# A change to a kernel

A Trainium2 kernel in raw Bass. Each change is traced through the code before it is run; then its result is given, and at the end why.

## The inputs

From the reference program:

~~~python
kernel_name = 'mk_flamingo_gated_d4_seqx_r8_7597c8'
~~~

The reference program's inputs, by name, type and shape:

~~~text
x: float32 [8, 256, 128]
ctx_2048: float32 [8, 64, 256]
mask_BxS2_if0: int32 [8, 64]
mask_BxS2_ik0: int32 [8, 64]
g_xattn: float32 [4]
g_ffn: float32 [4]
L0_xattn_W_in: float32 [128, 128]
L0_xattn_b_in: float32 [128]
L0_xattn_g_res: float32 [128]
L0_xattn_g_init: float32 [256]
L0_ffn_gate_w: float32 [128, 8]
L0_ffn_gate_b: float32 [8]
L0_ffn_w1: float32 [8, 128, 256]
L0_ffn_b1: float32 [8, 256]
L0_ffn_w2: float32 [8, 128, 256]
L0_ffn_b2: float32 [8, 256]
L0_ffn_wg: float32 [8, 256, 256]
L0_ffn_bg: float32 [8, 256]
L0_ffn_w3: float32 [8, 256, 128]
L0_ffn_b3: float32 [8, 128]
L1_xattn_w_qkv: float32 [384, 128]
L1_xattn_w_proj: float32 [128, 128]
L1_xattn_b_proj: float32 [128]
L1_ffn_in_proj_w: float32 [384, 128]
L1_ffn_in_proj_b: float32 [384]
L1_ffn_out_w: float32 [128, 128]
L1_ffn_out_b: float32 [128]
L1_ffn_ln1_g: float32 [128]
L1_ffn_ln1_b: float32 [128]
L1_ffn_router_w: float32 [8, 128]
L1_ffn_router_b: float32 [8]
L1_ffn_w1: float32 [8, 128, 128]
L1_ffn_b1: float32 [8, 128]
L1_ffn_w2: float32 [8, 128, 128]
L1_ffn_b2: float32 [8, 128]
L1_ffn_ln2_g: float32 [128]
L1_ffn_ln2_b: float32 [128]
L2_xattn_b: float32 [1]
L2_ffn_w_router: float32 [8, 128]
L2_ffn_w_gate: float32 [256, 128]
L2_ffn_w_down: float32 [8, 128, 256]
L3_xattn_Wq: float32 [128, 1024]
L3_xattn_Wkv: float32 [256, 2048]
L3_xattn_null_kv: float32 [2, 64]
L3_xattn_Wout: float32 [1024, 128]
L3_xattn_ln_scale: float32 [128]
L3_xattn_ln_bias: float32 [128]
L3_ffn_Wr: float32 [128, 8]
L3_ffn_W1: float32 [8, 128, 512]
L3_ffn_W2: float32 [8, 512, 128]
~~~

## The kernel

This version passes the check below. Parts that the changes do not touch are left out, as marked.

~~~python
import math
from contextlib import ExitStack
import concourse.bass as bass
from concourse import mybir
F32 = mybir.dt.float32
I32 = mybir.dt.int32
BF16 = mybir.dt.bfloat16
ALU = mybir.AluOpType
ACT = mybir.ActivationFunctionType
AX = mybir.AxisListType
P = 128
B, S, D = 8, 256, 128
NT = B * S // P
SC, DC = 64, 256
E = 8
GROUP = 4
NG = NT // GROUP
CHUNK = GROUP * P
# ... lines 19 to 26 left out
        self.tensor, self.size, self.at = tensor, size, 0
    def take(self, n):
        a = self.at
        self.at += n
        assert self.at <= self.size, (self.at, self.size)
        return self.tensor[:, a:a + n]
class Core:
    def __init__(self, nc, ctx, d):
        self.nc, self.ctx, self.d = nc, ctx, d
        self.psum = ctx.enter_context(nc.psum_tensor("psum", [P, 8, 512], F32))
        self.bank = [self.psum[:, i, :] for i in range(8)]
        self.X = self.sb("X", [P, NT, D])
        self.XN = self.sb("XN", [P, NT, D])
        self.XT = self.sb("XT", [P, NT * P])
        self.stats = self.sb("stats", [P, NT, 6])
        self.moments = self.sb("moments", [P, NT, 2])
        self.veps = self.sb("veps", [P, NT])
        self.rstd = self.sb("rstd", [P, NT])
        self.gates = self.sb("gates", [P, 8])
        self.scratch_tensor = self.sb("scratch", [P, 12544])
        self.C = self.sb("C", [P, 4, DC])
        self.CT = self.sb("CT", [P, 2, B * SC])
        self.C2 = self.sb("C2", [P, B, DC])
        self.norms = self.turns = 0
        self.stats_done, self.moments_done = self.sem("stats_done"), self.sem("moments_done")
        self.veps_done, self.rstd_done = self.sem("veps_done"), self.sem("rstd_done")
        self.normed, self.transposed = self.sem("normed"), self.sem("transposed")
        self.turned_done = self.sem("turned_done")
# ... lines 55 to 66 left out
    def sb(self, name, shape, dt=F32):
        return self.ctx.enter_context(self.nc.sbuf_tensor(name, shape, dt))
# ... lines 69 to 72 left out
        self.sem, self.n = c.sem(name), 0
    def link(self, eng, ins):
        eng.wait_ge(self.sem, self.step(ins))
# ... lines 76 to 79 left out
class Norm:
    def __init__(self, c, src, dst, mul=1.0, add=EPS, turned=None):
        self.c, self.src, self.dst, self.mul, self.add = c, src, dst, mul, add
        self.tiles_before, self.groups_before = NT * c.norms, NG * c.norms
        c.norms += 1
        self.at = 0
        self.turn = Turn(c, dst, turned, c.normed, GROUP, self.tiles_before) if turned is not None else None
    def stats(self, v, g, ready=None):
        c = self.c
        assert g == self.at
        self.at += 1
        for j in range(GROUP * g, GROUP * g + GROUP):
            if ready is not None:
                v.wait_ge(ready, j + 1)
            v.bn_stats(c.stats[:, j, :], self.src[:, j, :]).then_inc(c.stats_done, 1)
        for j in range(GROUP * g, GROUP * g + GROUP):
            v.wait_ge(c.stats_done, self.tiles_before + j + 1)
            v.bn_aggr(c.moments[:, j, :], c.stats[:, j, :]).then_inc(c.moments_done, 1)
    def normalize(self, v, g):
        c = self.c
        v.wait_ge(c.rstd_done, self.groups_before + g + 1)
        for j in range(GROUP * g, GROUP * g + GROUP):
            v.tensor_scalar(self.dst[:, j, :], self.src[:, j, :], c.moments[:, j, 0:1],
                            c.rstd[:, j:j + 1], ALU.subtract, ALU.mult).then_inc(c.normed, 1)
    def add_to(self, v, g, scale, sums, done):
        c = self.c
        v.wait_ge(c.rstd_done, self.groups_before + g + 1)
        tiles = range(GROUP * g, GROUP * g + GROUP)
        for j in tiles:
            v.scalar_tensor_tensor(self.dst[:, j, :], self.src[:, j, :], c.moments[:, j, 0:1], scale,
                                   ALU.subtract, ALU.mult).then_inc(c.normed, 1)
        for j in tiles:
            v.wait_ge(c.normed, self.tiles_before + j + 1)
            last = v.scalar_tensor_tensor(sums[:, j, :], self.dst[:, j, :], c.rstd[:, j:j + 1], sums[:, j, :],
                                          ALU.mult, ALU.add)
        last.then_inc(done, 1)
    def dve(self, v, ready=None):
        done = 0
        for g in range(self.at, NG):
            self.stats(v, g, ready)
            if g:
                self.normalize(v, done)
                done += 1
        for g in range(done, NG):
            self.normalize(v, g)
# ... lines 125 to 139 stand in the diff
        self.turn.act(a)
class Turn:
    def __init__(self, c, src, dst, ready, per_group, base=0, banks=(6, 7)):
        self.c, self.src, self.dst, self.ready, self.per_group = c, src, dst, ready, per_group
        self.base, self.banks, self.before = base, banks, NG * c.turns
        c.turns += 1
# ... lines 146 to 166 stand in the diff
    def wait(self, eng, step):
        eng.wait_ge(self.sem, self.at[step])
class Load:
    def __init__(self, c, name):
        self.sem, self.parts, self.issued = c.sem(name + "_loaded"), [], False
    def add(self, dst, src):
        self.parts.append((dst, src))
        return self
    def issue(self, eng):
# ... lines 176 to 178 left out
        for dst, src in self.parts:
            eng.dma_start(dst, src).then_inc(self.sem, 16)
    def wait(self, eng):
        eng.wait_ge(self.sem, 16 * len(self.parts))
class Constants:
    def __init__(self, c):
        self.c = c
# ... lines 186 to 192 stand in the diff
        c.expert_m8 = c.sb("expert_m8", [P, E])
        c.column = c.sb("column", [P, S])
        c.row64 = c.sb("row64", [P, 1])
        c.head16 = c.sb("head16", [P, 8])
        c.parity = c.sb("parity", [P, 8])
        c.tile8 = c.sb("tile8", [P, NT])
        c.spread8 = c.sb("spread8", [E, P])
        c.decay = c.sb("decay", [P, P])
        c.decayT = c.sb("decayT", [P, P])
        self.own = c.pool_chain
        c.constants_done = c.sem("constants_done")
    def pool(self, g):
        c, own = self.c, self.own
        def select(t, pattern, base, mult, op=ALU.is_ge, fill=0.0):
            own.link(g, g.affine_select(out=t, in_=t, compare_op=op, fill=fill, base=base,
                                        pattern=pattern, channel_multiplier=mult))
        own.link(g, g.memset(c.ident[:], 0.0))
        select(c.ident[:], [[-1, P]], 0, 1, ALU.not_equal, 1.0)
        g.memset(c.minus_half[:], -0.5)
        g.memset(c.decay[:], DECAY)
        own.link(g, g.memset(c.ones[:], 1.0))
        own.link(g, g.memset(c.before[:], 1.0))
        select(c.before[:], [[1, P]], -1, -1)
# ... lines 216 to 224 stand in the diff
        own.link(g, g.memset(c.tile8[:], 1.0))
        select(c.tile8[:], [[-E, NT]], 0, 1)
        select(c.tile8[:], [[E, NT]], E - 1, -1)
        own.link(g, g.memset(c.spread8[:], 0.0))
        select(c.spread8[:, :].rearrange("e (j f) -> e j f", f=E), [[0, NT], [1, E]], 0, -1, ALU.not_equal, 1.0)
        par = c.parity[:, :].rearrange("p (k a) -> p k a", a=2)
        own.link(g, g.memset(c.parity[:], 0.0))
        g.memset(par[0:64, :, 0], 1.0)
        own.link(g, g.memset(par[64:128, :, 1], 1.0))
        own.link(g, g.iota(c.expert_m8[:], pattern=[[1, E]], base=-E, channel_multiplier=0,
               allow_small_or_imprecise_dtypes=True))
        own.link(g, g.iota(c.column[:], pattern=[[1, S]], base=0, channel_multiplier=0,
               allow_small_or_imprecise_dtypes=True))
        own.link(g, g.iota(c.row64[0:64, :], pattern=[[0, 1]], base=0, channel_multiplier=1,
               allow_small_or_imprecise_dtypes=True))
        g.iota(c.row64[64:128, :], pattern=[[0, 1]], base=0, channel_multiplier=1,
               allow_small_or_imprecise_dtypes=True).then_inc(c.constants_done, 1)
class DepoolStage:
    def __init__(self, c):
        self.c = c
        sc, d = c.scratch(), c.d
        self.norm = Norm(c, c.X, c.XN, 1.0 + EPS, EPS * EPS, c.XT)
        self.WinT = c.sb("WinT", [P, D])
        self.Wg = c.sb("Wg", [P, D])
        self.g_res = c.sb("g_res", [P, 1])
        self.b_in = c.sb("b_in", [1, D])
        self.lens = c.sb("lens", [P, 4], I32)
        self.small = c.sb("a_small", [P, 7, 4])
        self.g_init = sc.take(D)
# ... lines 254 to 264 stand in the diff
                     .add(self.g_res[:], d["L0_xattn_g_res"])
                     .add(self.WinT[:], d["L0_xattn_W_in"])
# ... lines 267 to 290 stand in the diff
        own.link(v, v.tensor_tensor(sm[:, 3, :], sm[:, 1, :], sm[:, 2, :], ALU.add))
# ... lines 292 to 298 stand in the diff
                                        c.bank[4 + k][:, :], 1.0, None, ALU.min))
# ... lines 300 to 326 stand in the diff
        a.activation(c.gates[:], c.gates_in[:], ACT.Tanh).then_inc(c.gates_done, 1)
        self.load.wait(a)
        for k in range(4):
            if k:
# ... lines 331 to 346 stand in the diff
        for a in range(4):
            last = t.matmul(c.bank[5][:, a * D:(a + 1) * D], c.ones[0:1, :], self.b_in[0:1, :], start=False,
                            stop=(a == 3))
        last.then_inc(self.from_pe.sem, 1)
# ... lines 351 to 373 stand in the diff
        self.c = c
        self.small = c.sb("routing_small", [P, 16, NT])
        self.wide = c.sb("routing_wide", [P, 8, NT, E])
    def rows(self, k):
        return self.small[:, k, :]
    def table(self, k):
        return self.wide[:, k, :, :]
    def first(self, v, own, values, biggest, onehot, index):
# ... lines 382 to 387 left out
        own.link(v, v.tensor_tensor(onehot, place, bc(index[:, :, None], shape), ALU.is_equal))
    def hide(self, v, own, values, onehot, left):
        own.link(v, v.scalar_tensor_tensor(left, onehot, -3.0e38, values, ALU.mult, ALU.add))
class Router:
# ... lines 392 to 394 left out
    def pe(self, t, weights):
        c = self.c
        for j in range(NT):
            last = t.matmul(c.bank[0][:, j * E:(j + 1) * E], c.XT[:, j * P:(j + 1) * P], weights,
                            start=True, stop=True)
        last.then_inc(c.logits_done, 1)
# ... lines 401 to 404 left out
        c, own, shape = self.c, self.c.dve_chain, (P, NT, E)
# ... lines 406 to 411 left out
    def act(self, a, values):
        a.wait_ge(self.c.shift_done, self.n)
        a.activation(values, values, ACT.Exp).then_inc(self.c.exp_done, 1)
class ExpertBias:
    def __init__(self, c, table, bias, arena):
        self.c, self.table, self.bias = c, table, bias
        self.turned = arena.take(P)
        self.rows = arena.take(NT * D).rearrange("p (j d) -> p j d", j=NT)
        self.before, self.products_before = 2 * c.spreads, NG * c.spreads
# ... lines 421 to 424 left out
    def spread_act(self, a):
        c = self.c
        a.wait_ge(c.rows_turned, self.before + 1)
        for j in range(NT):
            last = a.activation(self.rows[:, j, :], c.bank[5][:, 0:D], ACT.Copy, scale=c.tile8[:, j:j + 1])
        last.then_inc(c.rows_copied, 1)
    def pe(self, t):
        c = self.c
        t.transpose(c.bank[4][:, 0:P], self.table.rearrange("p j e -> p (j e)"), c.ident[:]) \
            .then_inc(c.rows_turned, 1)
        t.wait_ge(c.rows_copied, self.before + 2)
        for q in range(NG):
            t.matmul(c.bank[q][:, :], self.turned, self.rows[:, GROUP * q:GROUP * q + GROUP, :]
                     .rearrange("p j d -> p (j d)"), start=True, stop=True).then_inc(c.bias_products, 1)
    def act(self, a):
        c = self.c
        a.wait_ge(c.rows_turned, self.before + 2)
        a.activation(self.turned, c.bank[4][:, 0:P], ACT.Copy).then_inc(c.rows_copied, 1)
    def dve(self, v, rows, done):
        c = self.c
        for q in range(NG):
            v.wait_ge(c.bias_products, self.products_before + q + 1)
            j = GROUP * q
            v.tensor_tensor(rows[:, j:j + GROUP, :], rows[:, j:j + GROUP, :],
                            c.bank[q][:, :].rearrange("p (j d) -> p j d", d=D), ALU.add).then_inc(done, 1)
class SortedPairStage:
# ... lines 451 to 453 left out
    BLOCKS = (2 * B * S + E * (SLOTS - 1)) // SLOTS
    TILES = BLOCKS * HALVES
# ... lines 456 to 458 left out
    def __init__(self, c):
        self.c = c
        sc, d = c.scratch(), c.d
        self.norm = Norm(c, c.X, c.XN, 1.0, EPS, c.XT)
# ... lines 463 to 466 left out
        self.all_added = NG + NT
# ... lines 468 to 481 left out
        early.at = R * 1280
# ... lines 483 to 487 left out
        self.rows = sc.take(R * self.SLOTS).rearrange("p (u i d) -> p u i d", u=R, i=self.HALVES)
# ... lines 489 to 495 left out
        self.row = c.sb("b_row", [P, 1])
# ... lines 497 to 510 left out
        self.own, self.own_pool = c.dve_chain, c.pool_chain
# ... lines 512 to 523 left out
    def dve(self, v):
        c, s, own, r = self.c, self.s, self.own, self.c.routing
# ... lines 526 to 529 left out
        logits, left, one, two, chosen, totals, running = (r.table(k) for k in range(7))
        m1, m2, idx, gap, w1, w2, zeros = (r.rows(k) for k in range(7))
# ... lines 532 to 541 left out
        count, blocks, ends, starts, none = (self.counts[:, k, :] for k in range(5))
# ... lines 543 to 549 left out
        hit = (P, self.BLOCKS, E)
# ... lines 551 to 568 left out
        v.tensor_tensor(self.tile_hot, bc(c.column[:, None, 0:T], (P, n_all, T)), bc(high[:, :, None], (P, n_all, T)),
                        ALU.is_equal).then_inc(self.routed.sem, 1)
        for q in range(4):
            at = slice(8 * q, 8 * q + 8)
            v.tensor_tensor(self.place_hot[:, at, :], bc(self.place16[:, None, :], (P, 8, P)),
                            bc(low[:, at][:, :, None], (P, 8, P)), ALU.is_equal).then_inc(self.routed.sem, 1)
# ... lines 575 to 579 left out
        code, pad, back, at = (self.codes[:, k, :] for k in range(4))
# ... lines 581 to 617 left out
        def take(n):
            u = n % self.RING
            v.wait_ge(s["result"], n + 1)
            if n >= self.RING:
                v.wait_ge(self.scattered[u], 16 * self.HALVES * (n // self.RING))
            v.tensor_copy(self.outs[:, u, :, :].rearrange("p i d -> p (i d)"), c.bank[7][:, 0:self.SLOTS]) \
                .then_inc(s["out"], 1)
# ... lines 625 to 630 left out
        for g in range(NG):
            v.wait_ge(self.loaded[g], 64 * self.uses(g) + 32)
            v.wait_ge(s["added"], NG + GROUP * g)
# ... lines 634 to 636 left out
            for i in range(GROUP):
                j = GROUP * g + i
                v.wait_ge(own.sem, own.n - GROUP + i + 1)
                v.scalar_tensor_tensor(c.X[:, j, :], self.results[:, 1, j, :], w2[:, j:j + 1], c.X[:, j, :],
                                       ALU.mult, ALU.add).then_inc(s["added"], 1)
            if self.next is not None:
                v.wait_ge(s["added"], NG + GROUP * (g + 1))
                self.next.norm.stats(v, g)
    def pool(self, g):
        c, s, own = self.c, self.s, self.own_pool
        own.link(g, g.iota(self.code16[:, :, :].rearrange("p (i j) t -> p i j t", i=2),
                           pattern=[[NT, 2], [1, NT], [0, self.TILES]], base=1, channel_multiplier=0,
# ... lines 649 to 657 left out
        if self.next is not None:
            g.wait_ge(self.before.s["added"], self.before.all_added)
# ... lines 660 to 712 left out
    def act(self, a):
# ... lines 714 to 721 left out
        def take_rows(n):
# ... lines 723 to 725 left out
            a.activation(self.xt[:, n % 2, :], c.bank[6][:, 0:self.SLOTS], ACT.Copy).then_inc(s["xt"], 1)
# ... lines 727 to 752 left out
    def pe(self, t):
# ... lines 754 to 757 left out
        self.norm.turn.wait(t, NG)
# ... lines 759 to 770 left out
        def turn(n):
# ... lines 772 to 825 left out
class HeadsStage:
# ... lines 827 to 831 left out
        self.c, self.all_added = c, NT
        sc, d = c.scratch(), c.d
        self.norm = Norm(c, c.X, c.XN, 1.0, EPS, c.XT)
# ... lines 835 to 840 left out
        more = sc.take(4 * 512)
# ... lines 842 to 866 left out
        for first, count in ((0, 3), (3, 2), (5, 1)):
# ... lines 868 to 872 left out
        c, s, own = self.c, self.s, self.c.pool_chain
# ... lines 874 to 884 left out
        c, s, own = self.c, self.s, self.c.pool_chain
# ... lines 886 to 908 left out
    def pe(self, t):
# ... lines 910 to 912 left out
        bank = c.bank
        bank16 = [bank[k].bitcast(BF16) for k in range(8)]
        def project(b, i):
            self.norm.turn.wait(t, b // 2 + 1)
            if b >= 2:
                t.wait_ge(s["added"], 2 * (b - 1))
            elif b == 1:
                self.norm.turn.wait(t, NG)
# ... lines 921 to 923 left out
        def turn(rows, i, k, out):
# ... lines 925 to 998 left out
        def values(b, j):
            if j == 0:
                if b:
                    t.wait_ge(s["added"], 2 * b)
# ... lines 1003 to 1030 left out
        def project_out(b):
# ... lines 1032 to 1035 left out
            last.then_inc(s["product"], 1)
# ... lines 1037 to 1074 left out
    def act(self, a):
        c, s = self.c, self.s
        self.norm.act(a)
        bank = c.bank
        a.wait_ge(s["ones_set"], 1)
        def split(b):
            for i in range(2):
# ... lines 1082 to 1086 left out
                a.activation(self.rest[:, 1, 16 * i:16 * i + 16, :], rows[1], ACT.Copy).then_inc(s["split"], 1)
                a.activation(self.v_rows(b % 2, i)[:, :, 0:8], rows[2], ACT.Copy).then_inc(s["split"], 1)
# ... lines 1089 to 1104 left out
        def copy_out(b):
            a.wait_ge(s["o_t"], b + 1)
            a.activation(self.OT, bank[6][:, 0:S], ACT.Copy).then_inc(s["o_turned"], 1)
# ... lines 1108 to 1133 left out
    def dve(self, v):
        c, s = self.c, self.s
        self.norm.dve(v)
        bank, own = c.bank, c.dve_chain
# ... lines 1138 to 1150 left out
        def next_stats(b):
            if b % 2 and self.next is not None:
                v.wait_ge(s["added"], 2 * b + 2)
# ... lines 1154 to 1203 left out
        def add(b):
            v.wait_ge(s["product"], b + 1)
            v.wait_ge(s["values"], 1)
            for i in range(2):
                j = 2 * b + i
                v.scalar_tensor_tensor(c.X[:, j, :], bank[6][:, S + i * P:S + (i + 1) * P],
                                       c.gates[:, 1:2], c.X[:, j, :], ALU.mult, ALU.add).then_inc(s["added"], 1)
# ... lines 1211 to 1236 left out
class AcrossStage:
# ... lines 1238 to 1241 left out
        self.c, self.all_added = c, NG
        sc, d = c.scratch(), c.d
        self.norm = Norm(c, c.X, c.XN, 1.0, EPS, c.XT)
# ... lines 1245 to 1272 left out
        self.own = c.dve_chain
# ... lines 1274 to 1292 left out
    def pool(self, g):
# ... lines 1294 to 1296 left out
        self.norm.turn.wait(g, NG)
# ... lines 1298 to 1321 left out
        own = c.pool_chain
# ... lines 1323 to 1325 left out
    def dve(self, v):
        c, s, own, r = self.c, self.s, self.own, self.c.routing
# ... lines 1328 to 1382 left out
        for q in range(NG):
            v.wait_ge(s["out"], q + 1)
            tiles = c.XN[:, GROUP * q:GROUP * q + GROUP, :]
# ... lines 1386 to 1392 left out
        logits, left, one, two = (r.table(k) for k in range(4))
# ... lines 1394 to 1401 left out
        v.tensor_tensor(one, bc(c.expert_m8[:, None, :], shape), bc(i1[:, :, None], shape), ALU.is_equal) \
            .then_inc(s["pick"], 1)
        v.wait_ge(s["pick"], 1)
# ... lines 1405 to 1417 left out
        for q in range(NG):
            self.ln2.add_to(v, q, self.affine[:, 2, :], c.X, s["added"])
            if self.next is not None:
                v.wait_ge(s["added"], q + 1)
                self.next.norm.stats(v, q)
    def scale_shift(self, v, norm, k, done):
        for q in range(NG):
            tiles = self.c.XN[:, GROUP * q:GROUP * q + GROUP, :]
# ... lines 1426 to 1430 left out
    def act(self, a):
        c, s = self.c, self.s
        self.norm.act(a)
        for n in range(8, 16):
            a.wait_ge(s["qkv"], n + 1)
            a.activation(self.qkv[:, n, :], c.bank[n % 4][:, 0:3 * D], ACT.Copy).then_inc(s["copied"], 1)
        for m in range(2):
            a.wait_ge(s["shifted"], m + 1)
            a.activation(self.score[:, m], self.score[:, m], ACT.Exp, scale=self.SCALE).then_inc(s["exp"], 1)
        for q in range(NG):
            a.wait_ge(s["reduced"], 8 + 2 * q + 2)
            a.activation(c.XT[:, q * CHUNK:(q + 1) * CHUNK], c.bank[4 + q][:, :], ACT.Copy) \
                .then_inc(s["copied"], 1)
        self.h_turn.act(a)
        self.bias_sum.spread_act(a)
        self.router.act(a, c.routing.table(0))
        self.bias_sum.act(a)
        for n in range(E * NG):
            if n >= 2:
                a.wait_ge(s["result"], n - 1)
            a.wait_ge(s["hidden"], n + 1)
            a.activation(self.hidden[:, n % 2, :], c.bank[4 + n % 2][:, :], ACT.Gelu,
                         bias=self.b1[:, n // NG:n // NG + 1]).then_inc(s["gelu"], 1)
    def pe(self, t):
# ... lines 1455 to 1457 left out
        self.norm.turn.wait(t, NG)
# ... lines 1459 to 1495 left out
        t.wait_ge(s["pick"], 1)
# ... lines 1497 to 1517 left out
class MaskedStage:
# ... lines 1519 to 1521 left out
        self.c, self.all_added = c, NT
        sc, d = c.scratch(), c.d
        self.norm = Norm(c, c.X, c.XN, 1.0, EPS, c.XT)
# ... lines 1525 to 1539 left out
        self.own, self.own_pool = c.dve_chain, c.pool_chain
# ... lines 1541 to 1544 left out
    def pool(self, g):
        if self.helped is not None:
            g.wait_ge(self.before.s["added"], self.before.all_added)
            self.helped.zero_others(g, self.helped.kv_keys)
        self.norm.pool(g)
    def prepare(self, g):
        c, s, own = self.c, self.s, self.own_pool
# ... lines 1552 to 1562 left out
            g.tensor_copy(self.vals[:, b, :, 16], c.parity[:]).then_inc(s["operands"], 1)
    def dve(self, v):
        c, s, own = self.c, self.s, self.own
# ... lines 1566 to 1595 left out
        def add(j, divided):
            v.wait_ge(own.sem, divided)
            v.tensor_tensor(c.X[:, j, :], c.X[:, j, :], self.part, ALU.add).then_inc(s["added"], 1)
            if j % GROUP == GROUP - 1 and self.next is not None:
                v.wait_ge(s["added"], j + 1)
# ... lines 1601 to 1625 left out
    def act(self, a):
        c, s = self.c, self.s
        self.norm.act(a)
        def exponentials(j):
            a.wait_ge(s["shifted"], j + 1)
            a.activation(self.prob[:, j % 3, :], self.prob[:, j % 3, :], ACT.Exp).then_inc(s["exp"], 1)
        exponentials(0)
        for j in range(NT):
            u = j % 2
            if j + 1 < NT:
                exponentials(j + 1)
            a.wait_ge(s["p_t"], j + 1)
            if j >= 2:
                a.wait_ge(s["av"], j - 1)
            a.activation(self.probT[:, u, :], c.bank[2 + u][:, :], ACT.Copy).then_inc(s["p_turned"], 1)
            if self.helped is not None:
                self.helped.keys_act(a, j)
    def pe(self, t):
        c, s = self.c, self.s
        self.norm.pe(t)
        self.norm.turn.wait(t, NG)
# ... lines 1647 to 1653 left out
        def turn(j):
# ... lines 1655 to 1662 left out
        def values(j):
            u = j % 2
            t.wait_ge(s["p_turned"], j + 1)
            if j >= 2:
                t.wait_ge(s["added"], j - 1)
# ... lines 1668 to 1690 left out
        self.own = c.dve_chain
    def pe(self, t, chosen):
        c = self.c
        t.matmul(c.bank[1][:, 0:NT * E], c.before[:], chosen, start=True, stop=True)
        t.matmul(c.bank[2][:, 0:NT * E], c.ones[:], chosen, start=True, stop=True).then_inc(c.ranks_counted, 1)
    def dve(self, v, ranks, totals, running, zeros):
        c, own = self.c, self.own
        own.link(v, v.memset(zeros, 0.0))
        v.wait_ge(c.ranks_counted, self.nth)
        own.link(v, v.tensor_copy(totals, c.bank[2][:, 0:NT * E].rearrange("p (j e) -> p j e", e=E)))
        for e in range(E):
            last = v.tensor_tensor_scan(running[:, :, e], totals[:, :, e], zeros, 0.0, ALU.add, ALU.add)
        own.link(v, last)
        own.link(v, v.tensor_tensor(running, running, totals, ALU.subtract))
        own.link(v, v.tensor_tensor(ranks, c.bank[1][:, 0:NT * E].rearrange("p (j e) -> p j e", e=E), running,
                                    ALU.add))
class CapacityStage:
    CAPACITY = math.ceil(B * S / E * 1.25)
    def __init__(self, c):
        self.c, self.all_added = c, NT * E
        sc, d = c.scratch(), c.d
        self.norm = Norm(c, c.X, c.XN, 1.0, EPS, c.XT)
# ... lines 1713 to 1718 left out
        self.own = c.dve_chain
# ... lines 1720 to 1722 left out
    def dve(self, v):
        c, s, own, r = self.c, self.s, self.own, self.c.routing
        self.norm.dve(v)
        shape = (P, NT, E)
        prob, left, one, two, chosen, ranks, totals, running = (r.table(k) for k in range(8))
        m1, m2, i1, i2, zeros, total = (r.rows(k) for k in range(6))
# ... lines 1729 to 1744 left out
        v.tensor_scalar(one, one, c.gates[:, 6:7], None, ALU.mult).then_inc(s["combine"], 1)
        v.wait_ge(s["combine"], 1)
        n = 0
        for q in range(NT // 2):
            v.wait_ge(s["result"], q + 1)
            for e in range(E):
                for i in range(2):
                    j = 2 * q + i
                    if e:
                        v.wait_ge(s["added"], n - 1)
                    bank = c.bank[4 - 4 * (q % 2) + 2 * i + e // 4]
                    v.scalar_tensor_tensor(c.X[:, j, :], bank[:, (e % 4) * D:(e % 4 + 1) * D],
                                           one[:, j, e:e + 1], c.X[:, j, :], ALU.mult, ALU.add) \
                        .then_inc(s["added"], 1)
                    n += 1
            if q % 2 and self.next is not None:
                v.wait_ge(s["added"], n)
                self.next.norm.stats(v, q // 2)
    def pool(self, g):
        self.norm.pool(g)
        if self.next is not None:
            g.wait_ge(self.before.s["added"], self.before.all_added)
            self.next.prepare(g)
    def act(self, a):
        c, s = self.c, self.s
        self.norm.act(a)
        self.router.act(a, c.routing.table(0))
        for n in range(2 * NG):
            k, q = n % 2, n // 2
            a.wait_ge(s["hidden_in"], n + 1)
            a.activation(self.hidden[:, k, q * CHUNK:(q + 1) * CHUNK], c.bank[4 + n % 4][:, :], ACT.Silu) \
                .then_inc(s["hidden"], 1)
    def pe(self, t):
# ... lines 1778 to 1780 left out
        self.norm.turn.wait(t, NG)
        self.router.pe(t, self.router_w[:])
        for n in range(2 * NG):
# ... lines 1784 to 1786 left out
            t.matmul(c.bank[4 + n % 4][:, :], self.w_gate[:, k * P:(k + 1) * P],
                     c.XT[:, q * CHUNK:(q + 1) * CHUNK], start=True, stop=True).then_inc(s["hidden_in"], 1)
        t.wait_ge(s["hidden"], 2 * NG)
        for q in range(NT // 2):
# ... lines 1791 to 1794 left out
            if q >= 2:
                t.wait_ge(s["added"], 2 * E * (q - 1))
# ... lines 1797 to 1805 left out
class NullStage:
# ... lines 1807 to 1809 left out
        self.c, self.all_added = c, NG
        sc, d = c.scratch(), c.d
        ar = Arena(c.arena_tensor, 10240)
        self.norm = Norm(c, c.X, c.XN, 1.0, EPS, c.XT)
# ... lines 1814 to 1830 left out
        self.sums = ar.take(3 * 16).rearrange("p (u h) -> p u h", u=3)
# ... lines 1832 to 1837 left out
        self.own, self.zeros = c.dve_chain, 0
# ... lines 1839 to 1842 left out
    def prepare(self, g):
# ... lines 1844 to 1847 left out
        g.wait_ge(s["zeroed"], self.zeros)
# ... lines 1849 to 1855 left out
    def zero_others(self, g, kv):
        for half in range(2):
# ... lines 1858 to 1860 left out
            g.wait_ge(self.s["zeroed"], self.zeros)
# ... lines 1862 to 1896 left out
    def pool(self, g):
        c, s = self.c, self.s
        self.norm.pool(g)
        shift = self.affine[:, 1, :]
        c.pool_chain.link(g, g.tensor_scalar(shift, shift, c.gates[:, 3:4], None, ALU.mult))
        self.norm.wait_normed(g, NT)
        for j in range(NT):
            g.wait_ge(s["summed"], 2 * (j + 1))
            main = self.prob[:, j % 3, 0:1024].rearrange("p (h k) -> p h k", h=16)
            g.tensor_tensor(main, main, bc(self.sums[:, j % 3, :][:, :, None], (P, 16, 64)), ALU.mult) \
                .then_inc(s["divided"], 1)
            g.tensor_tensor(self.prob[:, j % 3, 1024:1040], self.prob[:, j % 3, 1024:1040],
                            self.sums[:, j % 3, :], ALU.mult).then_inc(s["divided"], 1)
            if j % 2 and j < 2 * NG:
                tiles = c.X[:, GROUP * (j // 2):GROUP * (j // 2) + GROUP, :]
                c.pool_chain.link(g, g.tensor_tensor(tiles, tiles, bc(shift[:, None, :], (P, GROUP, D)), ALU.add))
        self.post.pool(g)
    def pe(self, t):
        c, s, bank = self.c, self.s, self.c.bank
        self.load.wait(t)
        t.wait_ge(self.before.s["added"], self.before.all_added)
# ... lines 1918 to 1957 left out
        self.norm.turn.wait(t, NG)
# ... lines 1959 to 1970 left out
        def turn(j):
# ... lines 1972 to 2002 left out
    def act(self, a):
        c, s, bank = self.c, self.s, self.c.bank
        a.wait_ge(s["nulls"], 1)
        a.activation(self.null_keys, bank[0][:, 0:16], ACT.Copy, scale=self.SCALE).then_inc(s["nulls_copied"], 1)
        a.activation(self.null_vals, bank[1][0:16, 0:D], ACT.Copy).then_inc(s["nulls_copied"], 1)
        def take_half(n):
# ... lines 2009 to 2011 left out
            a.activation(self.kv[0:64, n % 4, :, 0, :], bank[2 + n % 2][0:64, :].rearrange("p (b n) -> p b n", b=B),
                         ACT.Copy).then_inc(s["kv_even"], 1)
        def take_fold(n):
            a.wait_ge(s["folded"], 16 + 2 * n + 1)
            a.activation(self.vals[:, 0:4, n, :], bank[4 + 2 * (n % 2)][:, :].rearrange("p (b n) -> p b n", b=4),
                         ACT.Copy).then_inc(s["copied_a"], 1)
# ... lines 2018 to 2038 left out
        def copy_result(j):
            a.wait_ge(s["out"], j + 1)
            a.activation(c.XN[:, j, :], bank[4 + j % 2][:, 256:256 + D], ACT.Copy).then_inc(s["out_copied"], 1)
# ... lines 2042 to 2048 left out
    def dve(self, v):
        c, s, own, bank = self.c, self.s, self.own, self.c.bank
# ... lines 2051 to 2109 left out
        for q in range(NG):
            self.post.add_to(v, q, self.affine[:, 0, :], c.X, s["added"])
            if self.next is not None:
                v.wait_ge(s["added"], q + 1)
                self.next.norm.stats(v, q)
class DispatchStage:
    CAPACITY = math.ceil(B * S * 1.0 / E)
    SLOTS = E * CAPACITY
    TILES = CAPACITY // P
    def __init__(self, c):
        self.c, self.all_added = c, NT
        sc, d = c.scratch(), c.d
        assert self.CAPACITY == self.TILES * P
        self.norm = Norm(c, c.X, c.XN, 1.0, EPS, c.XT)
# ... lines 2124 to 2132 left out
        self.rows = sc.take(NT * D).rearrange("p (j d) -> p j d", j=NT)
# ... lines 2134 to 2137 left out
        self.own = c.dve_chain
# ... lines 2139 to 2149 left out
    def pool(self, g):
        c, s = self.c, self.s
        self.norm.pool(g)
        g.wait_ge(s["slots"], 1)
        g.wait_ge(s["cleared"], 16 * NT)
        for j in range(NT):
            g.indirect_dma_start(self.taken, bass.IndirectOffsetOnAxis(ap=self.scatter_at[:, j:j + 1], axis=0),
                                 c.XN[:, j, :], None, bounds_check=self.SLOTS - 1, oob_is_err=False) \
                .then_inc(s["scattered"], 16)
        g.wait_ge(s["stored"], 16 * E)
        for j in range(NT):
            g.indirect_dma_start(self.rows[:, j, :], None, self.given,
                                 bass.IndirectOffsetOnAxis(ap=self.gather_at[:, j:j + 1], axis=0),
                                 bounds_check=self.SLOTS - 1, oob_is_err=False) \
                .then_inc(self.gathered[j // GROUP], 16)
# ... lines 2165 to 2176 left out
    def dve(self, v):
        c, s, own, r = self.c, self.s, self.own, self.c.routing
        self.norm.dve(v)
        shape = (P, NT, E)
        prob, tmp, one, chosen_at, ranks, totals, running = (r.table(k) for k in range(7))
        m1, i1, zeros, rank, kept, slot, weight = (r.rows(k) for k in range(7))
# ... lines 2183 to 2204 left out
        for j in range(NT):
            v.wait_ge(self.gathered[j // GROUP], c.gathered_before[j // GROUP] + 16 * GROUP)
            v.scalar_tensor_tensor(c.X[:, j, :], self.rows[:, j, :], weight[:, j:j + 1], c.X[:, j, :],
                                   ALU.mult, ALU.add).then_inc(s["added"], 1)
    def act(self, a):
        c, s = self.c, self.s
        self.norm.act(a)
        self.router.act(a, c.routing.table(0))
        self.slot_turn.act(a)
        def copy(e):
            a.wait_ge(s["result"], e + 1)
            a.activation(self.results[:, self.TILES * e:self.TILES * (e + 1), :].rearrange("p j d -> p (j d)"),
                         c.bank[4 + e % 2][:, 0:self.TILES * D], ACT.Copy).then_inc(s["copied"], 1)
        for e in range(E):
            a.wait_ge(s["hidden_in"], 2 * e + 1)
            if e >= 2:
                a.wait_ge(s["result"], e - 1)
            a.activation(self.hidden[:, e % 2, 0:2, :].rearrange("p k n -> p (k n)"),
                         c.bank[2 * (e % 2)][:, :], ACT.Relu).then_inc(s["hidden_a"], 1)
            if e:
                copy(e - 1)
        copy(E - 1)
    def pe(self, t):
# ... lines 2228 to 2230 left out
        self.norm.turn.wait(t, NG)
# ... lines 2232 to 2266 left out
def build(nc, d, out):
    with ExitStack() as ctx:
# ... lines 2269 to 2298 left out
        def _(sp):
# ... lines 2300 to 2308 left out
            for st in dispatch:
                st.clear(sp)
                if st.before is not None:
                    sp.wait_ge(st.before.before.s["result"], NT // 2)
                    sp.wait_ge(st.before.s["kv"], 16)
                st.expert_load.issue(sp)
                st.sync(sp)
            for g in range(NG):
                last = stages[-1]
                sp.wait_ge(last.s["added"], last.all_added * (g + 1) // NG)
# ... lines 2319 to 2333 left out
        def _(v):
            x_load.wait(v)
            v.wait_ge(c.gates_done, 1)
            for n, st in enumerate(stages):
                if n:
                    v.wait_ge(stages[n - 1].s["added"], stages[n - 1].all_added)
                st.dve(v)
        @block.tensor
        def _(t):
            for st in stages:
                if st.before is not None:
                    t.wait_ge(st.before.s["added"], st.before.all_added)
# ... lines 2346 to 2391 left out
~~~

## The check

Each version is built for the chip and then run in the instruction-level simulator with its race detector on. The run must end, and the outputs must be finite and agree with the reference within bounds. A version can fail by a data race, a semaphore race, a deadlock, NaN or inf, wrong values, a read of memory that it has not written, or a refusal by the build. The simulator fills memory that was never written with NaN and refuses most reads of bytes that still belong to an earlier tile.

## Change 1, to the kernel above

~~~diff
--- before.py
+++ after.py
@@ -125,15 +125,17 @@
     def wait_normed(self, eng, tiles):
         eng.wait_ge(self.c.normed, self.tiles_before + tiles)
     def pool(self, g_):
+        for g in range(NG):
+            self.pool_group(g_, g)
+    def pool_group(self, g_, g):
         c = self.c
-        for g in range(NG):
-            a, b = GROUP * g, GROUP * g + GROUP
-            g_.wait_ge(c.moments_done, self.tiles_before + b)
-            g_.tensor_scalar(c.veps[:, a:b], c.moments[:, a:b, 1], self.mul, self.add,
-                             ALU.mult, ALU.add).then_inc(c.veps_done, 1)
-            g_.wait_ge(c.veps_done, self.groups_before + g + 1)
-            g_.tensor_tensor(c.rstd[:, a:b], c.veps[:, a:b], c.minus_half[:, a:b],
-                             ALU.pow).then_inc(c.rstd_done, 1)
+        a, b = GROUP * g, GROUP * g + GROUP
+        g_.wait_ge(c.moments_done, self.tiles_before + b)
+        g_.tensor_scalar(c.veps[:, a:b], c.moments[:, a:b, 1], self.mul, self.add,
+                         ALU.mult, ALU.add).then_inc(c.veps_done, 1)
+        g_.wait_ge(c.veps_done, self.groups_before + g + 1)
+        g_.tensor_tensor(c.rstd[:, a:b], c.veps[:, a:b], c.minus_half[:, a:b],
+                         ALU.pow).then_inc(c.rstd_done, 1)
     def pe(self, t):
         self.turn.pe(t)
     def act(self, a):
@@ -146,21 +148,25 @@
     def wait(self, eng, groups):
         eng.wait_ge(self.c.turned_done, self.before + groups)
     def pe(self, t):
+        for g in range(NG):
+            self.pe_group(t, g)
+    def pe_group(self, t, g):
         c = self.c
+        t.wait_ge(self.ready, self.base + self.per_group * (g + 1))
+        if g >= 2:
+            self.wait(t, g - 1)
+        for i in range(GROUP):
+            last = t.transpose(c.bank[self.banks[g % 2]][:, i * P:(i + 1) * P],
+                               self.src[:, GROUP * g + i, :], c.ident[:])
+        last.then_inc(c.transposed, 1)
+    def act(self, a):
         for g in range(NG):
-            t.wait_ge(self.ready, self.base + self.per_group * (g + 1))
-            if g >= 2:
-                self.wait(t, g - 1)
-            for i in range(GROUP):
-                last = t.transpose(c.bank[self.banks[g % 2]][:, i * P:(i + 1) * P],
-                                   self.src[:, GROUP * g + i, :], c.ident[:])
-            last.then_inc(c.transposed, 1)
-    def act(self, a):
+            self.act_group(a, g)
+    def act_group(self, a, g):
         c = self.c
-        for g in range(NG):
-            a.wait_ge(c.transposed, self.before + g + 1)
-            a.activation(self.dst[:, g * CHUNK:(g + 1) * CHUNK], c.bank[self.banks[g % 2]][:, :],
-                         ACT.Copy).then_inc(c.turned_done, 1)
+        a.wait_ge(c.transposed, self.before + g + 1)
+        a.activation(self.dst[:, g * CHUNK:(g + 1) * CHUNK], c.bank[self.banks[g % 2]][:, :],
+                     ACT.Copy).then_inc(c.turned_done, 1)
 class Steps:
     def __init__(self, c, name, steps):
         self.sem, self.at = c.sem(name), {n: i + 1 for i, n in enumerate(steps.split())}
@@ -186,7 +192,7 @@
         c.ident = c.sb("ident", [P, P])
         c.ident16 = c.sb("ident16", [P, P], BF16)
         c.ones = c.sb("ones", [P, P])
-        c.half_ones = c.sb("half_ones", [P, P])
+        c.half_ones16 = c.sb("half_ones16", [P, P], BF16)
         c.half_upto = c.sb("half_upto", [P, P])
         c.before = c.sb("before", [P, P])
         c.minus_half = c.sb("minus_half", [P, NT])
@@ -216,9 +222,9 @@
         own.link(g, g.memset(c.half_upto[:], 1.0))
         select(c.half_upto[:], [[1, P]], 0, -1)
         own.link(g, g.memset(c.half_upto[0:64, 64:128], 0.0))
-        own.link(g, g.memset(c.half_ones[:], 1.0))
-        own.link(g, g.memset(c.half_ones[0:64, 64:128], 0.0))
-        own.link(g, g.memset(c.half_ones[64:128, 0:64], 0.0))
+        own.link(g, g.memset(c.half_ones16[:], 1.0))
+        own.link(g, g.memset(c.half_ones16[0:64, 64:128], 0.0))
+        own.link(g, g.memset(c.half_ones16[64:128, 0:64], 0.0))
         own.link(g, g.memset(c.head16[:], 1.0))
         select(c.head16[:], [[-16, 8]], 0, 1)
         select(c.head16[:], [[16, 8]], 15, -1)
@@ -254,11 +260,11 @@
         self.square = sc.take(DC)
         self.hp = sc.take(4 * D).rearrange("p (a d) -> p a d", a=4)
         self.states = sc.take(4 * D).rearrange("p (a d) -> p a d", a=4)
-        self.hit = sc.take(4 * S).rearrange("p (a t) -> p a t", a=4)
+        self.hit = sc.take(2 * S).bitcast(BF16).rearrange("p (a t) -> p a t", a=4)
         self.count = sc.take(4 * S).rearrange("p (a t) -> p a t", a=4)
         self.zeros = sc.take(S)
         self.pick = sc.take(4 * S).rearrange("p (a t) -> p a t", a=4)
-        self.all_added = NT
+        self.all_added = NG
         self.load = (Load(c, "a").add(c.C[:], d["ctx_pairs"])
                      .add(self.lens[:], d["patch_lens"])
                      .add(self.g_init, d["L0_xattn_g_init"][0:D].partition_broadcast(P))
@@ -267,24 +273,25 @@
                      .add(self.b_in[:], d["L0_xattn_b_in"][None, :]))
         self.own = c.dve_chain
         self.s = c.signals("a", "product added")
-        self.from_dve = Steps(c, "a_from_dve", "lengths patch0 patch1 patch2 patch3 hit0 hit1 hit2 hit3 picks")
+        self.from_dve = Steps(c, "a_from_dve", "lengths hit0 hit1 hit2 hit3 patch0 patch1 patch2 patch3 picks")
         self.from_act = Steps(c, "a_from_act", "square0 square1 square2 square3 states")
         self.from_pool = Steps(c, "a_from_pool", "patch_eps patch_rstd")
         self.from_pe = Steps(c, "a_from_pe", "ends scanned counted")
     def dve(self, v):
-        c, s, own, sm = self.c, self.s, self.own, self.small
+        c, s, own, sm, norm = self.c, self.s, self.own, self.small, self.norm
+        norm.stats(v, 0)
+        norm.stats(v, 1)
         v.wait_ge(c.constants_done, 1)
         own.link(v, v.tensor_scalar(c.decayT[:], c.ident[:], KEEP, None, ALU.mult))
         own.link(v, v.tensor_tensor_scan(c.decayT[:], c.decay[:], c.decayT[:], 0.0, ALU.mult, ALU.add))
         own.link(v, v.memset(c.decayT[0:64, 64:128], 0.0))
+        own.link(v, v.memset(self.zeros, 0.0))
         self.load.wait(v)
         own.link(v, v.tensor_copy(sm[:, 0, :], self.lens[:]))
         v.tensor_scalar(self.Wg[:], self.WinT[:], self.g_res[:, 0:1], None, ALU.mult) \
             .then_inc(self.from_dve.sem, 1)
-        self.from_pool.wait(v, "patch_rstd")
-        for a in range(4):
-            v.scalar_tensor_tensor(self.hp[:, a, :], c.C[:, a, 0:D], sm[:, 6, a:a + 1], self.g_init,
-                                   ALU.mult, ALU.mult).then_inc(self.from_dve.sem, 1)
+        norm.normalize(v, 0)
+        norm.stats(v, 2)
         self.from_pe.wait(v, "ends")
         own.link(v, v.tensor_scalar(sm[:, 1, :], c.bank[4][:, 0:4], -1.0, None, ALU.add))
         own.link(v, v.tensor_scalar(sm[:, 2, :], sm[:, 1, :], 0.0, float(S), ALU.is_lt, ALU.mult))
@@ -292,7 +299,12 @@
         for a in range(4):
             v.tensor_scalar(self.hit[:, a, :], c.column[:], sm[:, 3, a:a + 1], None, ALU.is_equal) \
                 .then_inc(self.from_dve.sem, 1)
-        own.link(v, v.memset(self.zeros, 0.0))
+        norm.normalize(v, 1)
+        self.from_pool.wait(v, "patch_rstd")
+        for a in range(4):
+            v.scalar_tensor_tensor(self.hp[:, a, :], c.C[:, a, 0:D], sm[:, 6, a:a + 1], self.g_init,
+                                   ALU.mult, ALU.mult).then_inc(self.from_dve.sem, 1)
+        norm.stats(v, 3)
         self.from_pe.wait(v, "counted")
         for k in range(2):
             own.link(v, v.tensor_scalar(self.count[:, 2 * k:2 * k + 2, :].rearrange("p a t -> p (a t)"),
@@ -300,27 +312,32 @@
         for a in range(4):
             own.link(v, v.tensor_tensor_scan(self.count[:, a, :], self.count[:, a, :], self.zeros, 0.0,
                                              ALU.add, ALU.add))
+        norm.normalize(v, 2)
         own.link(v, v.tensor_scalar(self.count[:, :, :], self.count[:, :, :], -1.0, 0.0, ALU.add, ALU.max))
         v.tensor_scalar(self.pick[:, :, :], self.count[:, :, :], float(SC - 1), c.row64[:, 0:1],
                         ALU.min, ALU.is_equal).then_inc(self.from_dve.sem, 1)
-        self.norm.dve(v)
-        for j in range(NT):
-            v.wait_ge(s["product"], j // 2 + 1)
-            v.scalar_tensor_tensor(c.X[:, j, :], c.bank[j // 2 % 4][:, (j % 2) * D:(j % 2 + 1) * D],
-                                   c.gates[:, 0:1], c.X[:, j, :], ALU.mult, ALU.add) \
+        norm.normalize(v, 3)
+        for q in range(NG):
+            tiles = slice(GROUP * q, GROUP * q + GROUP)
+            v.wait_ge(s["product"], q + 1)
+            rows = c.X[:, tiles, :].rearrange("p j d -> p (j d)")
+            v.scalar_tensor_tensor(rows, c.bank[q][:, :], c.gates[:, 0:1], rows, ALU.mult, ALU.add) \
                 .then_inc(s["added"], 1)
-            if j % GROUP == GROUP - 1 and self.next is not None:
-                v.wait_ge(s["added"], j + 1)
-                self.next.norm.stats(v, j // GROUP)
+            if self.next is not None:
+                v.wait_ge(s["added"], q + 1)
+                self.next.norm.stats(v, q)
     def pool(self, g):
         c, sm = self.c, self.small
+        self.norm.pool_group(g, 0)
+        self.norm.pool_group(g, 1)
         self.from_act.wait(g, "square3")
         g.tensor_scalar(sm[:, 5, :], sm[:, 4, :], 1.0 / DC, EPS, ALU.mult, ALU.add) \
             .then_inc(self.from_pool.sem, 1)
         self.from_pool.wait(g, "patch_eps")
         g.tensor_tensor(sm[:, 6, :], sm[:, 5, :], c.minus_half[:, 0:4], ALU.pow) \
             .then_inc(self.from_pool.sem, 1)
-        self.norm.pool(g)
+        self.norm.pool_group(g, 2)
+        self.norm.pool_group(g, 3)
     def act(self, a):
         c, sm = self.c, self.small
         c.gate_load.wait(a)
@@ -331,16 +348,21 @@
                 self.from_act.wait(a, "square%d" % (k - 1))
             a.activation(self.square, c.C[:, k, :], ACT.Square, accum_out=sm[:, 4, k:k + 1]) \
                 .then_inc(self.from_act.sem, 1)
+        self.norm.turn.act_group(a, 0)
+        self.norm.turn.act_group(a, 1)
         self.from_pe.wait(a, "scanned")
         a.activation(self.states[:, :, :].rearrange("p a d -> p (a d)"), c.bank[5][:, :], ACT.Copy) \
             .then_inc(self.from_act.sem, 1)
-        self.norm.act(a)
+        self.norm.turn.act_group(a, 2)
+        self.norm.turn.act_group(a, 3)
     def pe(self, t):
-        c, s = self.c, self.s
+        c, s, turn = self.c, self.s, self.norm.turn
         t.wait_ge(c.constants_done, 1)
         self.from_dve.wait(t, "lengths")
         t.matmul(c.bank[4][:, 0:4], c.half_upto[:], self.small[:, 0, :], start=True, stop=True) \
             .then_inc(self.from_pe.sem, 1)
+        turn.pe_group(t, 0)
+        turn.pe_group(t, 1)
         self.from_dve.wait(t, "patch3")
         t.matmul(c.bank[5][:, :], c.decayT[:], self.hp[:, :, :].rearrange("p a d -> p (a d)"),
                  start=True, stop=False)
@@ -351,23 +373,29 @@
         self.from_act.wait(t, "states")
         self.from_dve.wait(t, "hit3")
         for k in range(2):
-            last = t.matmul(c.bank[4 + k][:, :], c.half_ones[:],
+            last = t.matmul(c.bank[4 + k][:, :], c.half_ones16[:],
                             self.hit[:, 2 * k:2 * k + 2, :].rearrange("p a t -> p (a t)"),
                             start=True, stop=True)
         last.then_inc(self.from_pe.sem, 1)
-        self.norm.pe(t)
+        turn.pe_group(t, 2)
+        def embed(q):
+            turn.wait(t, q + 1)
+            for i in range(GROUP):
+                j = GROUP * q + i
+                t.matmul(c.bank[q][:, i * D:(i + 1) * D], c.XT[:, j * P:(j + 1) * P], self.Wg[:],
+                         start=(i == 0), stop=False)
+        embed(0)
+        embed(1)
+        turn.pe_group(t, 3)
+        embed(2)
+        embed(3)
         self.from_dve.wait(t, "picks")
-        for b in range(B):
-            h = slice(64 * (b % 2), 64 * (b % 2) + 64)
-            self.norm.turn.wait(t, b // 2 + 1)
-            if b >= 4:
-                t.wait_ge(s["added"], 2 * (b - 4) + 2)
-            for i in range(2):
-                j = 2 * b + i
-                out = c.bank[b % 4][:, i * D:(i + 1) * D]
-                t.matmul(out, c.XT[:, j * P:(j + 1) * P], self.Wg[:], start=True, stop=False)
-                last = t.matmul(out, self.pick[h, b // 2, i * P:(i + 1) * P], self.states[h, b // 2, :],
-                                start=False, stop=True)
+        for q in range(NG):
+            for i in range(GROUP):
+                h = 64 * (i // 2)
+                last = t.matmul(c.bank[q][:, i * D:(i + 1) * D],
+                                self.pick[h:h + 64, q, (i % 2) * P:(i % 2 + 1) * P],
+                                self.states[h:h + 64, q, :], start=False, stop=(i == GROUP - 1))
             last.then_inc(s["product"], 1)
 class Routing:
     def __init__(self, c):
~~~

### Trace

1. The hunks in order.
- `Norm.pool` is split into `pool_group`. It touches `veps`, `rstd`, `moments_done`, `veps_done` and `rstd_done`.
- `Turn.pe` and `Turn.act` are split per group. They touch banks 6 and 7, XT, `transposed` and `turned_done`.
- `half_ones` becomes `half_ones16` in BF16, with its three memsets.
- `hit` becomes a BF16 view of 512 fp32 words, and `all_added` goes from NT to NG.
- `from_dve` puts the hit steps before the patch steps.
- DVE interleaves the norm, moves the `zeros` memset earlier and adds 512 columns at a time.
- Pool, ACT and PE interleave the norm groups.
- PE counts in BF16, embeds into banks 0-3 one bank per group, then adds the picks.

2. Split helpers. `pool_group` waits for `self.tiles_before + b` and then `self.groups_before + g + 1`, as the loop did. `pe_group(t, 2)` waits `turned_done >= 1` and `pe_group(t, 3)` waits 2 before reusing banks 6 and 7. Other stages still get four groups from the loop wrappers. The helpers are equivalent.

3. BF16 operands. `sc.take(2 * S)` is 512 words. The bitcast gives 1024 elements, so `a=4` leaves t=256. An AP is already bitcast this way in `bank[k].bitcast(BF16)`. The writer is `v.tensor_scalar(self.hit[:, a, :], ... ALU.is_equal)`, which gives 0 or 1, exact in BF16. The stationary side is 0/1 in BF16 too, so the operands match and the sum is fp32 in PSUM. Each of the two matmuls is 2*256 = 512 columns, one bank. Whether an omitted line still names `half_ones` cannot be seen.

4. Does any step wait for a step behind it? The DVE order is: stats 0, 1; constants; zeros; load; lengths (`from_dve` 1); normalize 0; stats 2; wait ends; hits (2-5); normalize 1; wait patch_rstd; patches (6-9); stats 3; wait counted; scans; normalize 2; picks (10); normalize 3; adds.
- normalize 0 needs `rstd_done` 1. Pool runs group 0 right after the constants, with `moments_done` 4 from stats 0.
- "ends" needs only lengths, and PE issues it first.
- normalize 1 needs pool group 1, placed before the `square3` wait.
- patch_rstd needs square3. ACT does the squares before `act_group(a, 0)`.
- "counted" needs PE past `pe_group` 0 and 1 (`normed` 4 and 8, both already given), past patch3 (9), and past states. ACT reaches states after turning groups 0 and 1, whose transposes PE issued earlier. No cycle up to there.

5. The second half. normalize 2 needs `rstd_done` 3. Pool group 2 needs `moments_done` 12 from stats 2, issued long before. PE waits `normed` 12, then `embed(0)` and `embed(1)` wait `turned_done` 1 and 2. `pe_group(t, 3)` waits `normed` 16, and DVE gives it after the pick without waiting for PE. ACT turns groups 2 and 3 after states. `embed(3)` waits 4. DVE then waits `product` 1. The order is acyclic.

6. Step numbering. `Steps` assigns lengths=1, hit3=5, patch3=9, picks=10. The increments come from DVE alone in exactly that order. PE waits 1, 9, 5, 10. The 5 is already satisfied and harmless. `norm.stats` asserts `g == self.at`; calls 0, 1, 2, 3 come in order.

7. Are scalars ready? `minus_half` is read by pool group 0 earlier than before. Its memset is followed on Pool by many `own.link` waits on later instructions, starting with `own.link(g, g.memset(c.ones[:], 1.0))`. Each core writes and reads its own 16 partitions, because the memset and the pow cover the same partitions. `stats(v, 0)` reads X after `x_load.wait(v)` and needs no constant. `zeros` is linked before the scans. `sm[:, 6]` is read after `patch_rstd`. `count` is linked ahead of the pick; the `normalize` between the scans and the last `count` update writes only XN.

8. Banks 4 and 5. The counted matmul overwrites bank 4, which DVE read in `c.bank[4][:, 0:4]` under `own.link` before the hits; PE waits hit3. Bank 5 is overwritten after `states`, ACT's copy out of it. Both old readers are finished.

9. Accumulation in bank q. Embed i=0 has start=True and clears the bits of the whole 2 KiB bank on all four quadrants, as the Trainium skill (PSUM) states. i=1, 2 and 3 with start=False find clear bits in columns 128-511 and overwrite. Nothing restarts bank q afterwards: `pe_group(t, 3)` starts only in bank 7. The pick matmuls with start=False then add to set bits. For q=0, each column range is written once by embed, once by pick. The same holds for q=3. No unwritten element is read.

10. Pick indexing. The old form, for b and i, was half 64*(b%2), slot b//2, tile 2b+i. The new one, for q=1 and i=3, is h=64, slot 1, columns 128-255, tile 7. Old b=3, i=1 gives half 64, slot 1, columns 128-255, tile 7. They match. Both operands start on the same partition h.

11. Row tiles. In one bank, picks i=0 and 1 read rows 0-63 and i=2 and 3 rows 64-127, with all 128 output partitions. Formerly each bank kept one h: b and b+4 share parity. The Trainium skill (PSUM) says two TensorE writes from different row tiles of one tiling mode into one bank and quadrant raise a collision. Between i=1 and i=2 no wait stands. This is a real concern on the chip. It is two instructions of one in-order engine with disjoint columns, so no byte is contested. Whether the simulator's detector models the tile overlap is not shown by any printed line. This stays open as the chief risk.

12. The add. `rows` is [128, 512], contiguous over four tiles; `c.bank[q][:, :]` is 512 fp32. One input is in PSUM and the scalar is `gates[:, 0:1]`, so the operands are legal. Product q+1 comes from the last pick of bank q, and PE then goes to bank q+1, so DVE and PE are in different banks. All products follow `embed(3)`, hence `turned_done` 4 and `normed` 16, so every normalize read of X is complete before the first write.

13. Next stage. `added` reaches q+1 and `next.norm.stats(v, q)` reads just those tiles. `moments` and `rstd` are overwritten only after all four normalizes. `all_added = NG` equals four increments, and visible consumers use `before.all_added` or `stages[n - 1].all_added`. PE's next use of banks 0-3 comes behind that count. XT is rewritten only behind later PE transposes, themselves behind the embeds.

14. Weighing. No certain fault is found: waits are acyclic, counts agree, BF16 is exact and the bank flags are right. The riskiest new access is the start=False writing of whole banks 0-3. `start=(i == 0)` closes its data, while the row-tile overlap of step 11 is the remaining chance of a bank conflict. The forecast is that the version passes.

Verdict before the run: it passes the check (chance of passing: 80 in 100).

### Result

The version failed with a data race.

~~~text
PsumBankConflict: PSUM bank conflict (core 0): PE WRITE(psum) and the earlier PE WRITE(psum) both use PSUM bank 0, partitions 0-31, and nothing orders them: the earlier instruction is PE instruction #42 and engine PE is only synchronized with PE instructions through #32. PSUM collision: two Tensor Engine matmuls from different row tiles (stationary operands at SBUF partitions 0 and 64, tiling mode 64x128) write the same PSUM bank quadrant (partitions 0-127 and 0-127) without ordering. The PE array runs different row tiles of one tiling mode concurrently; on trn2 this is NRT error 1004 (PSUM_COLLISION) at 4 or more fp32 columns per matmul and silently wrong sums at 1-2 columns.
Prior Instruction I-6836 :  PE Matmult out=[dt.float32@psum_set+128:[[4096, 128], [1, 128]]] in=[dt.float32@scratch_set+896:[[12544, 64], [1, 128]], dt.float32@scratch_set+3328:[[12544, 64], [1, 128]]] start_tensor_calc=False stop_tensor_calc=False tile_size=(64, 128) tile_position=(0, 0) 
Current Instruction I-6837 :  PE Matmult out=[dt.float32@psum_set+256:[[4096, 128], [1, 128]]] in=[dt.float32@scratch_set+803712:[[12544, 64], [1, 128]], dt.float32@scratch_set+806016:[[12544, 64], [1, 128]]] start_tensor_calc=False stop_tensor_calc=False tile_size=(64, 128) tile_position=(64, 0) 
~~~

## Trying a fix

Step 11 found it: I-6836 and I-6837 are bank 0's picks `i=1` and `i=2`, at SBUF partitions 0 and 64. Queue order does not separate row tiles. This repair puts a completion wait between them; one wait between two passes serves all four banks.

~~~diff
--- before.py
+++ after.py
@@ -277,5 +277,5 @@
         self.from_act = Steps(c, "a_from_act", "square0 square1 square2 square3 states")
         self.from_pool = Steps(c, "a_from_pool", "patch_eps patch_rstd")
-        self.from_pe = Steps(c, "a_from_pe", "ends scanned counted")
+        self.from_pe = Steps(c, "a_from_pe", "ends scanned counted low")
     def dve(self, v):
         c, s, own, sm, norm = self.c, self.s, self.own, self.small, self.norm
@@ -391,11 +391,16 @@
         embed(3)
         self.from_dve.wait(t, "picks")
-        for q in range(NG):
-            for i in range(GROUP):
-                h = 64 * (i // 2)
-                last = t.matmul(c.bank[q][:, i * D:(i + 1) * D],
-                                self.pick[h:h + 64, q, (i % 2) * P:(i % 2 + 1) * P],
-                                self.states[h:h + 64, q, :], start=False, stop=(i == GROUP - 1))
-            last.then_inc(s["product"], 1)
+        for h in (0, 64):
+            if h:
+                last.then_inc(self.from_pe.sem, 1)
+                self.from_pe.wait(t, "low")
+            for q in range(NG):
+                for i in range(2):
+                    k = h // 32 + i
+                    last = t.matmul(c.bank[q][:, k * D:(k + 1) * D],
+                                    self.pick[h:h + 64, q, i * P:(i + 1) * P],
+                                    self.states[h:h + 64, q, :], start=False, stop=(k == GROUP - 1))
+                if h:
+                    last.then_inc(s["product"], 1)
 class Routing:
     def __init__(self, c):
~~~

All picks from partition 0 finish before any pick from partition 64 begins, since PE waits for the last low pick and matmuls complete in order. The fourth increment of `from_pe` follows the three that ACT and DVE count, so their waits stay sound. `product` still rises once per bank, after both halves. The remaining risk is a fault in the add or the next stage that the stopped run had not reached. Chance of passing: 86 in 100.

The patched version passed the check.

The pass confirms that the row-tile conflict was the fault and that the patch cures it; the patched version was not run on a chip. The repair spends one wait on all four banks, so it gives up some overlap: bank 0's high picks, its `product` and DVE's first add now also come after the low picks of banks 1 to 3. The rest of the change stays.

## Why change 1 failed

The rule goes by bank and quadrant, not by bytes: different row tiles of one tiling mode may not write one bank quadrant at once, and software must order them. It stands in the message and on the Trainium skill's PSUM page. Before the change, a bank's next visit, b+4, used the same half and followed a wait on `added`.

A chip would be harmed too: the page gives error 1004 at 4 or more fp32 columns, and each pick here has 128.

The trace in hindsight. Step 11 found the exact pair and cited the rule, then discounted it: "It is two instructions of one in-order engine with disjoint columns, so no byte is contested." It assumed that issue order on PE and separate columns protect the bank. The page it had just cited says the opposite, that software must order such writes, and the printed `h = 64 * (i // 2)` beside `c.bank[q]` meets its conditions. Leaving the question to what the detector models was no reason to forecast a pass.

Step 9 looked at the accumulate bits of bank q and step 10 at which rows are picked; both hold. Step 11's remark that each bank formerly kept one h is right, and should have shown what the change removed. Step 14 repeated the mistake by ranking a rule whose conditions were already fulfilled as a remaining chance. The trace named no second fault, and the patched version showed none.

To carry over. When matmuls with a contraction below 128 rows are regrouped by PSUM bank, list the start partition of the stationary operand for each write into a bank quadrant; two different row tiles of one tiling mode that share a bank quadrant need an ordering wait or an explicit drain between them, even with disjoint columns. Separate banks also remove the conflict.
